# Start credits from GpSimd on eight handshake semaphores, with their wait thresholds raised by one

A Trainium2 kernel in raw Bass, reviewed for correctness before it was run.

## The reference

~~~python
import numpy as np
import jax
import jax.numpy as jnp
def _softmax(x, axis=-1):
    return jax.nn.softmax(x, axis=axis)
def _gelu(x):
    return jax.nn.gelu(x, approximate=True)
def _silu(x):
    return jax.nn.silu(x)
def _sigmoid(x):
    return jax.nn.sigmoid(x)
def _layernorm(x, axis=-1, eps=1e-05):
    m = jnp.mean(x, axis=axis, keepdims=True)
    v = jnp.var(x, axis=axis, keepdims=True)
    return (x - m) / jnp.sqrt(v + eps)
def _scatter_add(tgt, idx, src, axis=0):
    return tgt.at[idx].add(src)
def _segment_sum(src, seg, n):
    return jax.ops.segment_sum(src, seg, n)
kernel_name = 'mk_adj_resnorm_d1_adj_r2_d5c88d'
def setup_inputs(seed: int=0):
    np.random.seed(seed)
    _w = jnp.asarray
    def _rec_inputs():
        import jax
        import jax.numpy as jnp
        _gk = jax.random.key(seed)
        x = -0.0005207 + 1.001 * jax.random.normal(jax.random.fold_in(_gk, 1), (2048, 256), jnp.float32)
        _a = jax.random.bernoulli(jax.random.fold_in(_gk, 2), 0.00390625, (2048, 2048))
        _a = jnp.logical_or(_a, jnp.swapaxes(_a, -1, -2))
        _a = jnp.logical_or(_a, jnp.eye(2048, dtype=bool))
        adj = _a.astype(jnp.int32)
        return (x, adj)
    x, adj = _rec_inputs()
    def _L0_gnn_setup():
        import jax, jax.numpy as jnp
        import numpy as np
        N = 2048
        STATE_DIM = 256
        OUTPUT_DIM = 256
        N_STEPS = 5
        W_STD = 0.02
        def _lin_params(key, out_dim, in_dim):
            W = jax.random.normal(key, (out_dim, in_dim), dtype=jnp.float32) * W_STD
            b = jnp.zeros((out_dim,), dtype=jnp.float32)
            return (W, b)
        key = jax.random.key(seed)
        ks = jax.random.split(key, 10)
        prop_state = jax.random.normal(ks[0], (N, STATE_DIM), dtype=jnp.float32)
        A = jax.random.randint(ks[1], (N, N), 0, 2, dtype=jnp.int64)
        in_W, in_b = _lin_params(ks[2], STATE_DIM, STATE_DIM)
        out_W, out_b = _lin_params(ks[3], STATE_DIM, STATE_DIM)
        r_W, r_b = _lin_params(ks[4], STATE_DIM, 3 * STATE_DIM)
        z_W, z_b = _lin_params(ks[5], STATE_DIM, 3 * STATE_DIM)
        h_W, h_b = _lin_params(ks[6], STATE_DIM, 3 * STATE_DIM)
        o1_W, o1_b = _lin_params(ks[7], STATE_DIM, STATE_DIM)
        o2_W, o2_b = _lin_params(ks[8], OUTPUT_DIM, STATE_DIM)
        return {'prop_state': prop_state, 'A': A, 'in_W': in_W, 'in_b': in_b, 'out_W': out_W, 'out_b': out_b, 'r_W': r_W, 'r_b': r_b, 'z_W': z_W, 'z_b': z_b, 'h_W': h_W, 'h_b': h_b, 'o1_W': o1_W, 'o1_b': o1_b, 'o2_W': o2_W, 'o2_b': o2_b}
    _L0_gnn_all = _L0_gnn_setup()
    _L0_gnn_in = {k: v for k, v in _L0_gnn_all.items() if k in ('in_W', 'in_b', 'out_W', 'out_b', 'r_W', 'r_b', 'z_W', 'z_b', 'h_W', 'h_b', 'o1_W', 'o1_b', 'o2_W', 'o2_b')}
    del _L0_gnn_all
    return {'x': x, 'adj': adj, 'L0_gnn_in_W': _L0_gnn_in['in_W'], 'L0_gnn_in_b': _L0_gnn_in['in_b'], 'L0_gnn_out_W': _L0_gnn_in['out_W'], 'L0_gnn_out_b': _L0_gnn_in['out_b'], 'L0_gnn_r_W': _L0_gnn_in['r_W'], 'L0_gnn_r_b': _L0_gnn_in['r_b'], 'L0_gnn_z_W': _L0_gnn_in['z_W'], 'L0_gnn_z_b': _L0_gnn_in['z_b'], 'L0_gnn_h_W': _L0_gnn_in['h_W'], 'L0_gnn_h_b': _L0_gnn_in['h_b'], 'L0_gnn_o1_W': _L0_gnn_in['o1_W'], 'L0_gnn_o1_b': _L0_gnn_in['o1_b'], 'L0_gnn_o2_W': _L0_gnn_in['o2_W'], 'L0_gnn_o2_b': _L0_gnn_in['o2_b']}
def reference(x, adj, L0_gnn_in_W, L0_gnn_in_b, L0_gnn_out_W, L0_gnn_out_b, L0_gnn_r_W, L0_gnn_r_b, L0_gnn_z_W, L0_gnn_z_b, L0_gnn_h_W, L0_gnn_h_b, L0_gnn_o1_W, L0_gnn_o1_b, L0_gnn_o2_W, L0_gnn_o2_b):
    import jax
    import jax.numpy as jnp
    def _L0_gnn_ref(prop_state, A, in_W, in_b, out_W, out_b, r_W, r_b, z_W, z_b, h_W, h_b, o1_W, o1_b, o2_W, o2_b):
        import jax, jax.numpy as jnp
        import numpy as np
        N = 2048
        STATE_DIM = 256
        OUTPUT_DIM = 256
        N_STEPS = 5
        W_STD = 0.02
        def _lin_params(key, out_dim, in_dim):
            W = jax.random.normal(key, (out_dim, in_dim), dtype=jnp.float32) * W_STD
            b = jnp.zeros((out_dim,), dtype=jnp.float32)
            return (W, b)
        Af = A.astype(prop_state.dtype)
        AfT = Af.T
        state = prop_state
        for _ in range(N_STEPS):
            s_in = state @ in_W.T + in_b
            s_out = state @ out_W.T + out_b
            a_in = Af @ s_in
            a_out = AfT @ s_out
            a = jnp.concatenate([a_in, a_out, state], axis=-1)
            r = jax.nn.sigmoid(a @ r_W.T + r_b)
            z = jax.nn.sigmoid(a @ z_W.T + z_b)
            joined = jnp.concatenate([a_in, a_out, r * state], axis=-1)
            h_hat = jnp.tanh(joined @ h_W.T + h_b)
            state = (1.0 - z) * state + z * h_hat
        out = jnp.tanh(state @ o1_W.T + o1_b) @ o2_W.T + o2_b
        return out
    x = _layernorm(x + _L0_gnn_ref(x, adj, L0_gnn_in_W, L0_gnn_in_b, L0_gnn_out_W, L0_gnn_out_b, L0_gnn_r_W, L0_gnn_r_b, L0_gnn_z_W, L0_gnn_z_b, L0_gnn_h_W, L0_gnn_h_b, L0_gnn_o1_W, L0_gnn_o1_b, L0_gnn_o2_W, L0_gnn_o2_b), axis=-1)
    return x
_drawn_inputs = setup_inputs
def setup_inputs(seed=0):
    import zlib
    import numpy as np
    out = dict(_drawn_inputs(seed))
    spreads = {'L0_gnn_in_b': (0.0, 0.298),
     'L0_gnn_out_b': (0.0, 0.1),
     'L0_gnn_r_b': (0.0, 2.0),
     'L0_gnn_z_b': (0.0, 2.0),
     'L0_gnn_h_b': (0.0, 0.8),
     'L0_gnn_o1_b': (0.0, 0.1),
     'L0_gnn_o2_b': (0.0, 0.1)}
    factors = {'L0_gnn_r_W': 200.0}
    for name, (base, spread) in spreads.items():
        noise = np.random.default_rng([zlib.crc32(name.encode()), seed]).standard_normal(out[name].shape)
        drawn = base * np.exp(spread * noise) if base else spread * noise
        out[name] = jnp.asarray(drawn.astype(out[name].dtype))
    for name, factor in factors.items():
        out[name] = (out[name] * factor).astype(out[name].dtype)
    return out
~~~

## The kernel before

This version passed the check below.

~~~python
from contextlib import ExitStack
import concourse.bass as bass
from concourse import mybir
F32 = mybir.dt.float32
I32 = mybir.dt.int32
ALU = mybir.AluOpType
ACT = mybir.ActivationFunctionType
P = 128
CW = 512
EPS = 1e-5
N_STEPS = 5
def gnn_kernel(nc, x, adj, in_W, in_b, out_W, out_b, r_W, r_b, z_W, z_b, h_W, h_b,
               o1_W, o1_b, o2_W, o2_b, out):
    N, D = x.shape
    NB = N // P
    NC = N // CW
    DB = D // P
    BC = CW // P
    NG = 3
    KB = NG * DB
    R, Z, H = range(NG)
    with ExitStack() as ctx:
        def sb(name, shape, dt=F32):
            return ctx.enter_context(nc.sbuf_tensor(name, shape, dt))
        def pb(name, shape, dt=F32):
            return ctx.enter_context(nc.psum_tensor(name, shape, dt))
        def sem(name):
            return ctx.enter_context(nc.semaphore(name))
        a_dram = nc.dram_tensor("a_dram", [N, N], F32, kind="Internal").ap()
        at_dram = nc.dram_tensor("at_dram", [N, N], F32, kind="Internal").ap()
        ident = sb("ident", [P, P])
        xb = sb("xb", [P, NB, D])
        stateT = sb("stateT", [P, DB, N])
        lin_raw = sb("lin_raw", [P, 4, DB, D])
        lin_T = sb("lin_T", [P, 4, DB, D])
        gate_raw = sb("gate_raw", [P, DB, NG * D])
        gate_T = sb("gate_T", [P, NG, KB, D])
        gate_b = sb("gate_b", [P, NG, DB])
        o1_bc = sb("o1_bc", [P, DB])
        io_b = sb("io_b", [P, 2 * D])
        o2_bb = sb("o2_bb", [P, D])
        s_io = sb("s_io", [P, NB, 2 * D])
        a_io = sb("a_io", [P, 4, CW])
        gates = sb("gates", [P, NG, DB, CW])
        rs = sb("rs", [P, DB, CW])
        tmp = sb("tmp", [P, DB, CW])
        tile = sb("tile", [P, 2, 2, 2, CW])
        y = sb("y", [P, BC, D])
        stats = sb("stats", [P, BC, 6])
        mv = sb("mv", [P, BC, 2])
        rstd = sb("rstd", [P, BC])
        araw = s_io[:, 0:4, :].bitcast(I32)
        af = s_io[:, 4:8, :]
        att = s_io[:, 8:12, :]
        bank = [pb(f"bank{i}", [P, CW]) for i in range(8)]
        loaded = sem("loaded")
        ident_zeroed = sem("ident_zeroed")
        ident_ready = sem("ident_ready")
        prep_done = sem("prep_done")
        prep_copied = sem("prep_copied")
        gate_loaded = sem("gate_loaded")
        gate_used = sem("gate_used")
        xb_ready = sem("xb_ready")
        araw_loaded = sem("araw_loaded")
        af_ready = sem("af_ready")
        at_done = sem("at_done")
        att_ready = sem("att_ready")
        a_stored = sem("a_stored")
        proj_done = sem("proj_done")
        proj_read = sem("proj_read")
        tile_loaded = [sem(f"tile_loaded{i}") for i in range(2)]
        tile_used = sem("tile_used")
        agg_done = sem("agg_done")
        agg_read = sem("agg_read")
        gate_done = sem("gate_done")
        gate_read = sem("gate_read")
        rs_ready = sem("rs_ready")
        link = sem("link")
        state_ready = sem("state_ready")
        hid_done = sem("hid_done")
        hid_ready = sem("hid_ready")
        o_done = sem("o_done")
        o_read = sem("o_read")
        var_ready = sem("var_ready")
        std_ready = sem("std_ready")
        y_ready = sem("y_ready")
        y_stored = sem("y_stored")
        block = ctx.enter_context(nc.Block())
        LOADS = 4 + 3 * 1 + 1 + 2 + 1 + 1
        NLIN = 4 * DB
        x_v = x.rearrange("(b p) d -> p b d", p=P)
        @block.sync
        def _(sp):
            for n, w in enumerate((in_W, out_W, o1_W, o2_W)):
                sp.dma_start(lin_raw[:, n], w.rearrange("(b p) k -> p b k", p=P)).then_inc(loaded, 16)
            for g, b in enumerate((r_b, z_b, h_b)):
                sp.dma_start(gate_b[:, g], b.rearrange("(b p) -> p b", p=P), allow_slow_non_contiguous=True).then_inc(loaded, 16)
            sp.dma_start(o1_bc[:, :], o1_b.rearrange("(b p) -> p b", p=P), allow_slow_non_contiguous=True).then_inc(loaded, 16)
            sp.dma_start(io_b[:, 0:D], in_b.partition_broadcast(P)).then_inc(loaded, 16)
            sp.dma_start(io_b[:, D:], out_b.partition_broadcast(P)).then_inc(loaded, 16)
            sp.dma_start(o2_bb[:, :], o2_b.partition_broadcast(P)).then_inc(loaded, 16)
            sp.dma_start(xb[:, :, :], x_v).then_inc(loaded, 16)
            for g, w in enumerate((r_W, z_W, h_W)):
                if g:
                    sp.wait_ge(gate_used, g)
                sp.dma_start(gate_raw[:, :, :], w.rearrange("(b p) k -> p b k", p=P)).then_inc(gate_loaded, 16)
            with sp.Fori(0, NB) as b:
                column = sp.snap(b * P)
                sp.wait_ge(a_stored, b * 32)
                sp.dma_start(araw, adj[bass.ds(b * P, P), :].rearrange("p (c w) -> p c w", c=NC)).then_inc(araw_loaded, 16)
                sp.wait_ge(att_ready, (b + 1) * NC)
                sp.dma_start(a_dram[bass.ds(b * P, P), :].rearrange("p (c w) -> p c w", c=NC), af).then_inc(a_stored, 16)
                sp.dma_start(at_dram[:, bass.ds(column, P)].rearrange("(j p) i -> p j i", p=P),
                             att.rearrange("p c (j i) -> p (c j) i", i=P)).then_inc(a_stored, 16)
            sp.wait_ge(a_stored, NB * 32)
            a_v = a_dram.rearrange("(j p) i -> p j i", p=P)
            at_v = at_dram.rearrange("(j p) i -> p j i", p=P)
            with sp.Fori(0, N_STEPS * NC) as q:
                col = sp.snap((q % NC) * CW)
                for j in range(NB // 2):
                    n = q * (NB // 2) + j
                    if j >= 2:
                        sp.wait_ge(tile_used, n - 1)
                    else:
                        sp.wait_ge(tile_used, q * (NB // 2))
                    for m, v in enumerate((at_v, a_v)):
                        sp.dma_start(tile[:, j % 2, m], v[:, 2 * j:2 * j + 2, bass.ds(col, CW)])\
                          .then_inc(tile_loaded[j % 2], 16)
            with sp.Fori(0, NC) as c:
                sp.wait_ge(y_ready, (c + 1) * BC)
                sp.dma_start(out.rearrange("(b p) d -> p b d", p=P)[:, bass.ds(c * BC, BC), :], y[:, :, :]).then_inc(y_stored, 16)
            sp.wait_ge(y_stored, 16 * NC)
        @block.gpsimd
        def _(pool):
            nc.gpsimd.memset(ident[:, :], 0.0).then_inc(ident_zeroed, 1)
            pool.wait_ge(ident_zeroed, 1)
            nc.gpsimd.affine_select(out=ident[:, :], in_=ident[:, :], compare_op=ALU.not_equal, fill=1.0,
                                    base=0, pattern=[[-1, P]], channel_multiplier=1).then_inc(ident_ready, 1)
        @block.tensor
        def _(pe):
            pe.wait_ge(ident_ready, 1)
            pe.wait_ge(loaded, 16 * LOADS)
            n = 0
            for w in range(4):
                for k in range(DB):
                    if n >= 8:
                        pe.wait_ge(prep_copied, n - 7)
                    for b in range(DB):
                        last = nc.tensor.transpose(bank[n % 8][:, b * P:(b + 1) * P], lin_raw[:, w, b, k * P:(k + 1) * P], ident[:, :])
                    last.then_inc(prep_done, 1)
                    n += 1
            for g in range(NG):
                pe.wait_ge(gate_loaded, 16 * (g + 1))
                for k in range(KB):
                    if n >= 8:
                        pe.wait_ge(prep_copied, n - 7)
                    for b in range(DB):
                        last = nc.tensor.transpose(bank[n % 8][:, b * P:(b + 1) * P], gate_raw[:, b, k * P:(k + 1) * P], ident[:, :])
                    last.then_inc(prep_done, 1)
                    n += 1
            for d in range(DB):
                for c in range(NC):
                    pe.wait_ge(prep_copied, n - 7)
                    for b in range(BC):
                        last = nc.tensor.transpose(bank[n % 8][:, b * P:(b + 1) * P], xb[:, c * BC + b, d * P:(d + 1) * P], ident[:, :])
                    last.then_inc(prep_done, 1)
                    n += 1
            pe.wait_ge(prep_copied, n)
            with pe.Fori(0, NB) as b:
                pe.wait_ge(af_ready, b + 1)
                pe.wait_ge(att_ready, b * NC)
                for c in range(NC):
                    for j in range(BC):
                        last = nc.tensor.transpose(bank[c][:, j * P:(j + 1) * P], af[:, c, j * P:(j + 1) * P], ident[:, :])
                    last.then_inc(at_done, 1)
            pe.wait_ge(att_ready, NB * NC)
            pe.wait_ge(a_stored, NB * 32)
            with pe.Fori(0, N_STEPS) as t:
                pe.wait_ge(state_ready, t * NC * DB)
                for b in range(NB):
                    if b >= 2:
                        pe.wait_ge(proj_read, t * NB + b - 1)
                    for k in range(DB):
                        last = nc.tensor.matmul(bank[b % 2][:, :], stateT[:, k, b * P:(b + 1) * P],
                                                lin_T[:, 0:2, k, :], start=(k == 0), stop=(k == DB - 1))
                    last.then_inc(proj_done, 1)
                with pe.Fori(0, NC) as c:
                    q = t * NC + c
                    pe.wait_ge(proj_read, (t + 1) * NB)
                    pe.wait_ge(agg_read, 4 * q)
                    for j in range(NB):
                        if j % 2 == 0:
                            pe.wait_ge(tile_loaded[j // 2 % 2], 32 * (q * (NB // 4) + j // 4 + 1))
                        for m in range(2):
                            for d in range(DB):
                                last = nc.tensor.matmul(bank[2 + m * DB + d][:, :],
                                                        s_io[:, j, m * D + d * P:m * D + (d + 1) * P],
                                                        tile[:, j // 2 % 2, m, j % 2, :],
                                                        start=(j == 0), stop=(j == NB - 1))
                        if j == NB - 1:
                            last.then_inc(agg_done, 1)
                        if j % 2 == 1:
                            if j == NB - 1:
                                pe.wait_ge(agg_done, q + 1)
                                pe.sem_inc(tile_used, 1)
                            else:
                                last.then_inc(tile_used, 1)
                    pe.wait_ge(agg_read, 4 * (q + 1))
                    for s in range(NG * DB):
                        g, e = s // DB, s % DB
                        pe.wait_ge(gate_read, q * NG * DB + (s - 1 if s >= 2 else 0))
                        for k in range(KB):
                            if k < 4:
                                rhs = a_io[:, k, :]
                            elif g == H:
                                if k == 4:
                                    pe.wait_ge(rs_ready, (q + 1) * DB)
                                rhs = rs[:, k - 4, :]
                            else:
                                rhs = stateT[:, k - 4, bass.ds(c * CW, CW)]
                            last = nc.tensor.matmul(bank[6 + s % 2][:, :], gate_T[:, g, k, e * P:(e + 1) * P], rhs,
                                                    start=(k == 0), stop=(k == KB - 1))
                        last.then_inc(gate_done, 1)
            pe.wait_ge(state_ready, N_STEPS * NC * DB)
            pe.wait_ge(gate_read, N_STEPS * NC * NG * DB)
            with pe.Fori(0, NC) as c:
                pe.wait_ge(hid_ready, c * DB)
                for e in range(DB):
                    for k in range(DB):
                        last = nc.tensor.matmul(bank[e][:, :], lin_T[:, 2, k, e * P:(e + 1) * P],
                                                stateT[:, k, bass.ds(c * CW, CW)], start=(k == 0), stop=(k == DB - 1))
                    last.then_inc(hid_done, 1)
                pe.wait_ge(hid_ready, (c + 1) * DB)
                pe.wait_ge(o_read, c * BC)
                for b in range(BC):
                    for k in range(DB):
                        last = nc.tensor.matmul(bank[2 + b][:, 0:D], rs[:, k, b * P:(b + 1) * P],
                                                lin_T[:, 3, k, :], start=(k == 0), stop=(k == DB - 1))
                    last.then_inc(o_done, 1)
        @block.scalar
        def _(act):
            with act.Fori(0, N_STEPS * NC) as q:
                act.wait_ge(state_ready, q * DB)
                for s in range(NG * DB):
                    g, e = s // DB, s % DB
                    act.wait_ge(gate_done, q * NG * DB + s + 1)
                    nc.scalar.activation(gates[:, g, e, :], bank[6 + s % 2][:, :], ACT.Tanh if g == H else ACT.Sigmoid,
                                         bias=gate_b[:, g, e:e + 1]).then_inc(gate_read, 1)
            with act.Fori(0, NC) as c:
                act.wait_ge(o_done, c * BC)
                for e in range(DB):
                    act.wait_ge(hid_done, c * DB + e + 1)
                    nc.scalar.activation(rs[:, e, :], bank[e][:, :], ACT.Tanh, bias=o1_bc[:, e:e + 1]).then_inc(hid_ready, 1)
                act.wait_ge(var_ready, c + 1)
                nc.scalar.activation(rstd[:, :], mv[:, :, 1], ACT.Sqrt).then_inc(std_ready, 1)
        @block.vector
        def _(dve):
            n = 0
            for w in range(4):
                for k in range(DB):
                    dve.wait_ge(prep_done, n + 1)
                    nc.vector.tensor_copy(lin_T[:, w, k, :], bank[n % 8][:, 0:D]).then_inc(prep_copied, 1)
                    n += 1
            for g in range(NG):
                for k in range(KB):
                    dve.wait_ge(prep_done, n + 1)
                    if k == KB - 1:
                        dve.sem_inc(gate_used, 1)
                    nc.vector.tensor_copy(gate_T[:, g, k, :], bank[n % 8][:, 0:D]).then_inc(prep_copied, 1)
                    n += 1
            for d in range(DB):
                for c in range(NC):
                    dve.wait_ge(prep_done, n + 1)
                    nc.vector.tensor_copy(stateT[:, d, c * CW:(c + 1) * CW], bank[n % 8][:, :]).then_inc(prep_copied, 1)
                    n += 1
            nc.vector.tensor_tensor(xb[:, :, :], xb[:, :, :], o2_bb[:, :].unsqueeze(1).broadcast_to([P, NB, D]), ALU.add).then_inc(xb_ready, 1)
            with dve.Fori(0, NB) as b:
                dve.wait_ge(araw_loaded, 16 * (b + 1))
                nc.vector.tensor_copy(af, araw).then_inc(af_ready, 1)
                for c in range(NC):
                    dve.wait_ge(at_done, b * NC + c + 1)
                    nc.vector.tensor_copy(att[:, c, :], bank[c][:, :]).then_inc(att_ready, 1)
            dve.wait_ge(a_stored, NB * 32)
            with dve.Fori(0, N_STEPS) as t:
                for b in range(NB):
                    dve.wait_ge(proj_done, t * NB + b + 1)
                    nc.vector.tensor_tensor(s_io[:, b, :], bank[b % 2][:, :], io_b[:, :], ALU.add).then_inc(proj_read, 1)
                with dve.Fori(0, NC) as c:
                    q = t * NC + c
                    dve.wait_ge(agg_done, q + 1)
                    for k in range(4):
                        nc.vector.tensor_copy(a_io[:, k, :], bank[2 + k][:, :]).then_inc(agg_read, 1)
                    st = stateT[:, :, bass.ds(c * CW, CW)]
                    for e in range(DB):
                        dve.wait_ge(gate_read, q * NG * DB + e + 1)
                        nc.vector.tensor_tensor(rs[:, e, :], gates[:, R, e, :], stateT[:, e, bass.ds(c * CW, CW)], ALU.mult).then_inc(rs_ready, 1)
                    for e in range(DB):
                        se = stateT[:, e, bass.ds(c * CW, CW)]
                        u = 2 * (q * DB + e)
                        dve.wait_ge(gate_read, q * NG * DB + H * DB + e + 1)
                        nc.vector.tensor_tensor(tmp[:, e, :], gates[:, H, e, :], se, ALU.subtract).then_inc(link, 1)
                        dve.wait_ge(link, u + 1)
                        nc.vector.tensor_tensor(tmp[:, e, :], tmp[:, e, :], gates[:, Z, e, :], ALU.mult).then_inc(link, 1)
                        dve.wait_ge(link, u + 2)
                        nc.vector.tensor_tensor(se, se, tmp[:, e, :], ALU.add).then_inc(state_ready, 1)
            link0 = 2 * N_STEPS * NC * DB
            LN = 2 * BC + 1 + 2
            for c in range(NC):
                dve.wait_ge(y_stored, 16 * c)
                at = link0 + c * LN
                for b in range(BC):
                    dve.wait_ge(o_done, c * BC + b + 1)
                    nc.vector.tensor_tensor(y[:, b, :], bank[2 + b][:, 0:D], xb[:, c * BC + b, :], ALU.add).then_inc(o_read, 1)
                for b in range(BC):
                    dve.wait_ge(o_read, c * BC + b + 1)
                    nc.vector.bn_stats(stats[:, b, :], y[:, b, :]).then_inc(link, 1)
                for b in range(BC):
                    dve.wait_ge(link, at + b + 1)
                    nc.vector.bn_aggr(mv[:, b, :], stats[:, b, :]).then_inc(link, 1)
                dve.wait_ge(link, at + 2 * BC)
                nc.vector.tensor_scalar(mv[:, :, 1], mv[:, :, 1], EPS, None, ALU.add).then_inc(var_ready, 1)
                dve.wait_ge(std_ready, c + 1)
                nc.vector.reciprocal(rstd[:, :], rstd[:, :]).then_inc(link, 3)
                dve.wait_ge(link, at + 2 * BC + 3)
                for b in range(BC):
                    nc.vector.tensor_scalar(y[:, b, :], y[:, b, :], mv[:, b, 0:1], rstd[:, b:b + 1], ALU.subtract, ALU.mult).then_inc(y_ready, 1)
_INS = ["x", "adj"] + ["L0_gnn_" + n for n in ("in_W", "in_b", "out_W", "out_b", "r_W", "r_b", "z_W", "z_b", "h_W", "h_b",
                                              "o1_W", "o1_b", "o2_W", "o2_b")]
def kernel(**inputs):
    import numpy as _np
    import concourse.bacc as _bacc
    from concourse import mybir as _mybir
    from concourse.bass_utils import run_bass_kernel_spmd as _run
    nc = _bacc.Bacc("TRN2", target_bir_lowering=False, num_devices=1)
    arrays, args = {}, []
    for name in _INS:
        a = _np.ascontiguousarray(inputs[name])
        arrays[f"in_{name}_dram"] = a
        args.append(nc.dram_tensor(f"in_{name}_dram", a.shape, _mybir.dt.from_np(a.dtype), kind="ExternalInput").ap())
    out = nc.dram_tensor("out_0_dram", inputs["x"].shape, _mybir.dt.float32, kind="ExternalOutput").ap()
    gnn_kernel(nc, *args, out)
    r = _run(nc, [arrays], core_ids=[0])
    return r.results[0]["out_0_dram"]
~~~

## The change

In the earlier kernel, the first-trip waits on the "buffer is free" semaphores asked for zero and so tested nothing. Here GpSimd gives each of eight handshake semaphores one credit at the start of the block. Every wait on those semaphores asks for one more than before, so the first trip waits on a real increment and later trips keep their meaning. The unrolled wait on `y_stored` is skipped for the first chunk instead.

~~~diff
--- before.py
+++ after.py
@@ -105,25 +105,25 @@
                     sp.wait_ge(gate_used, g)
                 sp.dma_start(gate_raw[:, :, :], w.rearrange("(b p) k -> p b k", p=P)).then_inc(gate_loaded, 16)
             with sp.Fori(0, NB) as b:
                 column = sp.snap(b * P)
-                sp.wait_ge(a_stored, b * 32)
+                sp.wait_ge(a_stored, 1 + b * 32)
                 sp.dma_start(araw, adj[bass.ds(b * P, P), :].rearrange("p (c w) -> p c w", c=NC)).then_inc(araw_loaded, 16)
-                sp.wait_ge(att_ready, (b + 1) * NC)
+                sp.wait_ge(att_ready, 1 + (b + 1) * NC)
                 sp.dma_start(a_dram[bass.ds(b * P, P), :].rearrange("p (c w) -> p c w", c=NC), af).then_inc(a_stored, 16)
                 sp.dma_start(at_dram[:, bass.ds(column, P)].rearrange("(j p) i -> p j i", p=P),
                              att.rearrange("p c (j i) -> p (c j) i", i=P)).then_inc(a_stored, 16)
-            sp.wait_ge(a_stored, NB * 32)
+            sp.wait_ge(a_stored, 1 + NB * 32)
             a_v = a_dram.rearrange("(j p) i -> p j i", p=P)
             at_v = at_dram.rearrange("(j p) i -> p j i", p=P)
             with sp.Fori(0, N_STEPS * NC) as q:
                 col = sp.snap((q % NC) * CW)
                 for j in range(NB // 2):
                     n = q * (NB // 2) + j
                     if j >= 2:
-                        sp.wait_ge(tile_used, n - 1)
+                        sp.wait_ge(tile_used, 1 + n - 1)
                     else:
-                        sp.wait_ge(tile_used, q * (NB // 2))
+                        sp.wait_ge(tile_used, 1 + q * (NB // 2))
                     for m, v in enumerate((at_v, a_v)):
                         sp.dma_start(tile[:, j % 2, m], v[:, 2 * j:2 * j + 2, bass.ds(col, CW)])\
                           .then_inc(tile_loaded[j % 2], 16)
             with sp.Fori(0, NC) as c:
@@ -131,8 +131,10 @@
                 sp.dma_start(out.rearrange("(b p) d -> p b d", p=P)[:, bass.ds(c * BC, BC), :], y[:, :, :]).then_inc(y_stored, 16)
             sp.wait_ge(y_stored, 16 * NC)
         @block.gpsimd
         def _(pool):
+            for s in (a_stored, tile_used, att_ready, state_ready, agg_read, gate_read, hid_ready, o_read):
+                pool.sem_inc(s, 1)
             nc.gpsimd.memset(ident[:, :], 0.0).then_inc(ident_zeroed, 1)
             pool.wait_ge(ident_zeroed, 1)
             nc.gpsimd.affine_select(out=ident[:, :], in_=ident[:, :], compare_op=ALU.not_equal, fill=1.0,
                                     base=0, pattern=[[-1, P]], channel_multiplier=1).then_inc(ident_ready, 1)
@@ -167,17 +169,17 @@
                     n += 1
             pe.wait_ge(prep_copied, n)
             with pe.Fori(0, NB) as b:
                 pe.wait_ge(af_ready, b + 1)
-                pe.wait_ge(att_ready, b * NC)
+                pe.wait_ge(att_ready, 1 + b * NC)
                 for c in range(NC):
                     for j in range(BC):
                         last = nc.tensor.transpose(bank[c][:, j * P:(j + 1) * P], af[:, c, j * P:(j + 1) * P], ident[:, :])
                     last.then_inc(at_done, 1)
-            pe.wait_ge(att_ready, NB * NC)
-            pe.wait_ge(a_stored, NB * 32)
+            pe.wait_ge(att_ready, 1 + NB * NC)
+            pe.wait_ge(a_stored, 1 + NB * 32)
             with pe.Fori(0, N_STEPS) as t:
-                pe.wait_ge(state_ready, t * NC * DB)
+                pe.wait_ge(state_ready, 1 + t * NC * DB)
                 for b in range(NB):
                     if b >= 2:
                         pe.wait_ge(proj_read, t * NB + b - 1)
                     for k in range(DB):
@@ -186,9 +188,9 @@
                     last.then_inc(proj_done, 1)
                 with pe.Fori(0, NC) as c:
                     q = t * NC + c
                     pe.wait_ge(proj_read, (t + 1) * NB)
-                    pe.wait_ge(agg_read, 4 * q)
+                    pe.wait_ge(agg_read, 1 + 4 * q)
                     for j in range(NB):
                         if j % 2 == 0:
                             pe.wait_ge(tile_loaded[j // 2 % 2], 32 * (q * (NB // 4) + j // 4 + 1))
                         for m in range(2):
@@ -204,12 +206,12 @@
                                 pe.wait_ge(agg_done, q + 1)
                                 pe.sem_inc(tile_used, 1)
                             else:
                                 last.then_inc(tile_used, 1)
-                    pe.wait_ge(agg_read, 4 * (q + 1))
+                    pe.wait_ge(agg_read, 1 + 4 * (q + 1))
                     for s in range(NG * DB):
                         g, e = s // DB, s % DB
-                        pe.wait_ge(gate_read, q * NG * DB + (s - 1 if s >= 2 else 0))
+                        pe.wait_ge(gate_read, 1 + q * NG * DB + (s - 1 if s >= 2 else 0))
                         for k in range(KB):
                             if k < 4:
                                 rhs = a_io[:, k, :]
                             elif g == H:
@@ -220,28 +222,28 @@
                                 rhs = stateT[:, k - 4, bass.ds(c * CW, CW)]
                             last = nc.tensor.matmul(bank[6 + s % 2][:, :], gate_T[:, g, k, e * P:(e + 1) * P], rhs,
                                                     start=(k == 0), stop=(k == KB - 1))
                         last.then_inc(gate_done, 1)
-            pe.wait_ge(state_ready, N_STEPS * NC * DB)
-            pe.wait_ge(gate_read, N_STEPS * NC * NG * DB)
+            pe.wait_ge(state_ready, 1 + N_STEPS * NC * DB)
+            pe.wait_ge(gate_read, 1 + N_STEPS * NC * NG * DB)
             with pe.Fori(0, NC) as c:
-                pe.wait_ge(hid_ready, c * DB)
+                pe.wait_ge(hid_ready, 1 + c * DB)
                 for e in range(DB):
                     for k in range(DB):
                         last = nc.tensor.matmul(bank[e][:, :], lin_T[:, 2, k, e * P:(e + 1) * P],
                                                 stateT[:, k, bass.ds(c * CW, CW)], start=(k == 0), stop=(k == DB - 1))
                     last.then_inc(hid_done, 1)
-                pe.wait_ge(hid_ready, (c + 1) * DB)
-                pe.wait_ge(o_read, c * BC)
+                pe.wait_ge(hid_ready, 1 + (c + 1) * DB)
+                pe.wait_ge(o_read, 1 + c * BC)
                 for b in range(BC):
                     for k in range(DB):
                         last = nc.tensor.matmul(bank[2 + b][:, 0:D], rs[:, k, b * P:(b + 1) * P],
                                                 lin_T[:, 3, k, :], start=(k == 0), stop=(k == DB - 1))
                     last.then_inc(o_done, 1)
         @block.scalar
         def _(act):
             with act.Fori(0, N_STEPS * NC) as q:
-                act.wait_ge(state_ready, q * DB)
+                act.wait_ge(state_ready, 1 + q * DB)
                 for s in range(NG * DB):
                     g, e = s // DB, s % DB
                     act.wait_ge(gate_done, q * NG * DB + s + 1)
                     nc.scalar.activation(gates[:, g, e, :], bank[6 + s % 2][:, :], ACT.Tanh if g == H else ACT.Sigmoid,
@@ -279,9 +281,9 @@
                 nc.vector.tensor_copy(af, araw).then_inc(af_ready, 1)
                 for c in range(NC):
                     dve.wait_ge(at_done, b * NC + c + 1)
                     nc.vector.tensor_copy(att[:, c, :], bank[c][:, :]).then_inc(att_ready, 1)
-            dve.wait_ge(a_stored, NB * 32)
+            dve.wait_ge(a_stored, 1 + NB * 32)
             with dve.Fori(0, N_STEPS) as t:
                 for b in range(NB):
                     dve.wait_ge(proj_done, t * NB + b + 1)
                     nc.vector.tensor_tensor(s_io[:, b, :], bank[b % 2][:, :], io_b[:, :], ALU.add).then_inc(proj_read, 1)
@@ -291,29 +293,30 @@
                     for k in range(4):
                         nc.vector.tensor_copy(a_io[:, k, :], bank[2 + k][:, :]).then_inc(agg_read, 1)
                     st = stateT[:, :, bass.ds(c * CW, CW)]
                     for e in range(DB):
-                        dve.wait_ge(gate_read, q * NG * DB + e + 1)
+                        dve.wait_ge(gate_read, 1 + q * NG * DB + e + 1)
                         nc.vector.tensor_tensor(rs[:, e, :], gates[:, R, e, :], stateT[:, e, bass.ds(c * CW, CW)], ALU.mult).then_inc(rs_ready, 1)
                     for e in range(DB):
                         se = stateT[:, e, bass.ds(c * CW, CW)]
                         u = 2 * (q * DB + e)
-                        dve.wait_ge(gate_read, q * NG * DB + H * DB + e + 1)
+                        dve.wait_ge(gate_read, 1 + q * NG * DB + H * DB + e + 1)
                         nc.vector.tensor_tensor(tmp[:, e, :], gates[:, H, e, :], se, ALU.subtract).then_inc(link, 1)
                         dve.wait_ge(link, u + 1)
                         nc.vector.tensor_tensor(tmp[:, e, :], tmp[:, e, :], gates[:, Z, e, :], ALU.mult).then_inc(link, 1)
                         dve.wait_ge(link, u + 2)
                         nc.vector.tensor_tensor(se, se, tmp[:, e, :], ALU.add).then_inc(state_ready, 1)
             link0 = 2 * N_STEPS * NC * DB
             LN = 2 * BC + 1 + 2
             for c in range(NC):
-                dve.wait_ge(y_stored, 16 * c)
+                if c:
+                    dve.wait_ge(y_stored, 16 * c)
                 at = link0 + c * LN
                 for b in range(BC):
                     dve.wait_ge(o_done, c * BC + b + 1)
                     nc.vector.tensor_tensor(y[:, b, :], bank[2 + b][:, 0:D], xb[:, c * BC + b, :], ALU.add).then_inc(o_read, 1)
                 for b in range(BC):
-                    dve.wait_ge(o_read, c * BC + b + 1)
+                    dve.wait_ge(o_read, 1 + c * BC + b + 1)
                     nc.vector.bn_stats(stats[:, b, :], y[:, b, :]).then_inc(link, 1)
                 for b in range(BC):
                     dve.wait_ge(link, at + b + 1)
                     nc.vector.bn_aggr(mv[:, b, :], stats[:, b, :]).then_inc(link, 1)
~~~

## The check

The check is the build for the chip, then a run in the instruction-level simulator with its race detector on. The run must end, and the outputs must be finite and agree with the reference within bounds. The ways it can end:

A. it passes
B. a data race: two accesses to the same memory (SBUF, PSUM or DRAM) that nothing orders, a PSUM bank conflict among them
C. a semaphore race: a wait that different increments can meet, or an increment or clear that is not ordered with a wait and can change what the wait sees
D. deadlock or hang: instructions wait on each other for ever, whether the build finds the cycle, the simulator stops, or the run times out
E. NaN or inf turns up in an output or on the way
F. wrong values: finite, but they differ from the reference by more than the check allows
G. a read of memory that was never written or still holds another tile's data, or an access out of bounds
H. the build refuses the kernel: no space, an operand or instruction that the hardware rules do not allow, or a check of the builder such as low-precision accumulation
I. the chip stops the program with an error

## The review, before the run

Data movement, tile shapes, matmuls and numerics are untouched. The review therefore turns on the eight semaphores in `pool.sem_inc(s, 1)`. For each there are three questions: is every wait shifted, is the credit ordered before the other producer's first increment, and can a threshold be met early?

**Are all waits shifted?** An unshifted wait would pass one increment early.
- `a_stored`: SP in the loop and after it, PE once, DVE once. All four have `1 +`.
- `tile_used`: both SP branches. The `j >= 2` branch is now `1 + n - 1` = n. Slot `j % 2` was last used by pair n-2, whose release makes n-1 real increments, plus the credit gives n. Correct.
- `att_ready`: SP `1 + (b + 1) * NC`, PE `1 + b * NC` and `1 + NB * NC`. Complete.
- `state_ready`: PE at the step head and after the steps, ACT `1 + q * DB`. Complete.
- `agg_read`: two PE waits. `gate_read`: two on PE, two on DVE. `hid_ready`: two on PE. `o_read`: one on PE, one on DVE. Complete.
- `o_done`, `proj_read`, `rs_ready`, `link` and `tile_loaded` get no credit, and their waits are unchanged.

**Is the credit ordered before the other increments?** Otherwise 1 + n could be reached by n + 1 real increments without the credit.
- `a_stored`: SP waits for 1 at b = 0 before issuing any DMA that increments it.
- `att_ready`: PE waits for 1 before the first transposes. DVE increments only after `at_done`.
- `tile_used`: SP waits for 1 before the first tile loads. PE increments only after `tile_loaded`.
- `state_ready`: PE waits for 1 before the first projection. DVE's increment lies far downstream, and also behind ACT's own wait for 1.
- `agg_read`: PE waits for 1 before the aggregation. DVE increments after `agg_done`.
- `gate_read`: PE waits for 1 before the s = 0 matmuls. ACT increments after `gate_done`. DVE's first wait for 2 therefore means credit plus one ACT increment.
- `hid_ready`, `o_read`: PE waits for 1 before the matmuls that raise `hid_done` and `o_done`, which ACT and DVE need before incrementing.

In every case a wait for exactly 1 stands before the first other producer, so the counts are deterministic.

**Totals against final waits.** `a_stored`: 1 + 16 × 32 = 513, wait 513. `att_ready`: 1 + 64 = 65, wait 65. `state_ready`: 1 + 5 × 4 × 2 = 41, wait 41. `gate_read`: 1 + 120 = 121, wait 121. `agg_read`: 1 + 80, last wait 81. `tile_used`: the largest SP wait is n = 159 (q = 19, j = 7), below the final 161. `o_read`: 1 + 16 = 17, last DVE wait 1 + 12 + 3 + 1 = 17. Nothing waits for more than arrives.

**Deadlock.** The credits are GpSimd's first instructions and depend on nothing, so every new wait for 1 is met.

**Reuse in flight.** `y`: `if c:` drops only a wait for zero. Later chunks still wait for 16·c. `tile`, `s_io`, `a_io`, `rs` and the banks keep their previous thresholds relative to real increments.

**Least trust: `a_stored`.** It is now a DMA semaphore that also takes a plain +1. The Trainium skill, in "DMA: Bandwidth & Descriptors", advises a dedicated semaphore that is 0 at its first DMA use, with waits on multiples of 16. Here it is 1 at first use and waits are 32·b + 1. Counting still works: 33 needs the credit and both full 16s, since no other increment is outstanding. Only a strict tool rule against mixing, or against waits off a multiple of 16, would object, and the code shows no such rule.

A smaller doubt is `1 + b * 32`, which needs reflected addition on a loop value. The existing `4 * q` and `16 * (b + 1)` already use reflected multiplication. `sem_inc` itself is already used on PE and DVE.

ACT's first `o_done` wait is still zero, as in the version that passed.

Chances: A 78%, B 2%, C 9%, D 2%, E 0.5%, F 1%, G 0.5%, H 6%, I 1%.

Forecast: A.

## The result

The version passed the check.

## Which parts matter

Each of these was run through the same check:

- the change without its part at lines 123 to 171 (from `sp.wait_ge(tile_used, n - 1)`) of the kernel before: deadlocked ("DeadlockException: Deadlock detected! / simulate(): machine quiescent with 6 timeline(s) still parked — deadlock: /   core 0 I-1149: parked on SemWait { wait: SyncWait { sync_type: semaphore, id: 96, ant_name: Some("barrier_Pool_Activation_PE_DVE_SP_gather"), wait_mode: sem_ge_imm, wait_value: Some(4), wait_reg: None }, receive_overhead_ns: 8 }")
- the change without its part at lines 176 to 211 (from `pe.wait_ge(att_ready, NB * NC)`) of the kernel before: failed with a semaphore race ("SemaphoreRace: PE (I-368) waits for semaphore $112 a_stored >= 512, which can be met part-way through SP (I-93) (incremented it to 497), SP (I-96) (incremented it to 513): on hardware the wait may pass before all of it has landed.")
- the change without its part at lines 224 to 234 (from `pe.wait_ge(state_ready, N_STEPS * NC * DB)`) of the kernel before: failed with a data race ("RaceCondition: Single-core race (core 0) / WRITE(rs) without proper synchronization with prior op READ(rs) which is PE instruction #2506, but this WRITE is only synchronized with PE instructions through #2504. / Prior Instruction I-678 :  PE Matmult out=[dt.float32@bank2_set:[[512, 128], [1, 256]]] in=[dt.float32@lin_T_set+1792:[[2048, 128], [1, 256]], dt.float32@rs_set+512:[[1024, 128], [1, 128]]] start_tensor_calc=False stop_tensor_calc=True tile_size=(128, 128) tile_position=(0, 0)  update:S[o_done]++1")

## Why

It holds for two reasons: every wait on a credited semaphore was raised together with it, and the credit always arrives before any other increment of that semaphore.

**The credits.** `pool.sem_inc(s, 1)` stands first in GpSimd's program and waits for nothing, so every wait for 1 is met. The run without the part at lines 123 to 171 drops the credits, the raised SP waits on `tile_used`, and PE's raised `att_ready` wait in the transpose loop. It deadlocked.

By the code, SP at b = 0 then stands at `sp.wait_ge(a_stored, 1 + b * 32)`. The only other increments of `a_stored` come from SP's own two stores, later in the same loop body, so SP waits on itself. ACT likewise starts at `act.wait_ge(state_ready, 1 + q * DB)`, which only a much later DVE instruction can raise. The printed line names a barrier semaphore (`barrier_Pool_Activation_PE_DVE_SP_gather`), not these waits. That they are the origin is read from the code.

**`a_stored`.** The credit and 16 trips of 32 give 513, and PE, SP and DVE wait for `1 + NB * 32` = 513. The run without lines 176 to 211 left PE at 512. The tool reported that the wait can be met part-way through the two stores that bring the count to 497 and then 513. After 15 trips the count is 481, so 497 and 513 are the last trip's two stores. At 512, one of the 32 increments of those two stores may still be missing, so either store may not have landed in full. The same part also lowers PE's waits on `att_ready`, `state_ready`, `agg_read` and `gate_read`. The run stopped at `a_stored`, so it shows nothing about those.

**`hid_ready` and `rs`.** PE reads both halves of `rs` after `pe.wait_ge(hid_ready, 1 + (c + 1) * DB)`, which is 3 at c = 0: the credit and two ACT writes. Without lines 224 to 234 the wait is 2, met by the credit and one write. The tool then found a write to `rs` unordered with a PE read. The read's operands are bank 2 and `rs_set+512`, so b = 0 and k = 1, the half that ACT writes second. This is a data race, not a semaphore race, because here the credit and ACT's first write meet the wait whole and in a fixed order, and the entire second write goes unordered. The same part holds PE's final waits on `state_ready` and `gate_read`, its wait on `o_read` and its earlier wait on `hid_ready`, which this run does not test separately.

**Order of the credit.** If real increments could arrive before the credit, 1 + n could be met by n + 1 real ones. This cannot happen, because a wait for exactly 1 stands upstream of each other producer. SP waits for `a_stored` before its adjacency loads and for `tile_used` before its tile loads. PE waits for `att_ready`, `state_ready`, `agg_read`, `gate_read`, `hid_ready` and `o_read` before the matmuls or transposes that those producers depend on. A credit that real increments could arrive before was not run.

**Not settled.** No run left out SP's raised waits on `a_stored` and `att_ready`, ACT's `state_ready` wait, DVE's raised waits or the `if c:` on `y_stored`. Whether each of those raises is needed is argued only from the counts, and the `if c:` only drops a wait for zero. The zero waits were not an error: the version before passed with them, and `act.wait_ge(o_done, c * BC)` still asks for 0 at c = 0.

## On a chip

`a_stored` holds 1 when its first DMA increments it, and its waits are not multiples of 16. The Trainium skill, "DMA: Bandwidth & Descriptors", says to give a DMA a dedicated semaphore that is 0 at first use and to wait for multiples of 16. This kernel departs from that rule. The simulator accepted the mixture; no run shown says how a chip treats it.

## The review in hindsight

The forecast was right. It rested on two steps: the list under "Are all waits shifted?", which two of the runs bear out, and the question "Is the credit ordered before the other increments?", answered semaphore by semaphore and closed with "a wait for exactly 1 stands before the first other producer". The list of totals backed it: the `a_stored` total of 513 is exactly the value the tool printed when PE's raise was left out.

One sentence is too coarse: "An unshifted wait would pass one increment early." For `a_stored` one unit is a sixteenth of a DMA, so the wait can pass inside a single transfer, and the tool calls that a semaphore race. For `hid_ready` one unit is a whole ACT instruction, and the tool reported a data race. The review did not separate the two kinds of failure, though nothing in the forecast hung on it.

The review's least-trusted place, `a_stored`, was one of the places where a slip proved to fail. Its doubt about mixing a plain +1 with DMA increments did not stop the simulator.

## What to carry to other kernels

When a semaphore gets a constant credit, list every wait on it across all engines and raise each one; in the two runs that left a group of PE's waits behind, one gave a semaphore race on a DMA semaphore and the other a data race through a compute one. Raised waits with the credit gone ended in a deadlock, so check that the place that gives the credit does not itself wait, directly or through other engines, on anything that needs the credit. Check also that a wait for the credit stands ahead of every other increment of that semaphore. For a DMA semaphore used like `a_stored`, check that each threshold equals the credit plus the sum of the complete increments of every transfer issued on it by then, since one unit short can be met before a transfer has landed. A credit on a DMA semaphore also departs from the skill's rule that it be 0 at its first DMA use, even where the counts add up.
